# A change to a kernel

A Trainium2 kernel in raw Bass. Each change is traced through the code before it is run; then its result is given, and at the end why.

## The inputs

The reference program's inputs, by name, type and shape:

~~~text
x: float32 [8, 512, 512]
condB_theta: float32 [8]
condB_phi: float32 [8]
itok_B_34_63: int32 [8]
fside_Bx16xSxS_0: float32 [8, 16, 512, 512]
itok_B_0_15: int32 [8]
condB_dt: float32 [8]
mask_Bx1xSxS_bk0: bool [8, 1, 512, 512]
L1_cond_W_ada: float32 [512, 1024]
L1_cond_b_ada: float32 [1024]
L1_cond_Wq: float32 [512, 512]
L1_cond_bq: float32 [512]
L1_cond_Wk: float32 [512, 512]
L1_cond_bk: float32 [512]
L1_cond_Wv: float32 [512, 512]
L1_cond_bv: float32 [512]
L1_cond_Wo: float32 [512, 512]
L1_cond_bo: float32 [512]
L1_cond_W1: float32 [512, 2048]
L1_cond_b1: float32 [2048]
L1_cond_W2: float32 [2048, 512]
L1_cond_b2: float32 [512]
L1_cond_g2: float32 [512]
L1_cond_beta2: float32 [512]
L2_cond_down_W: float32 [128, 512]
L2_cond_down_b: float32 [128]
L2_cond_up_W: float32 [512, 128]
L2_cond_up_b: float32 [512]
L2_cond_expert_W: float32 [16, 128, 128]
L2_cond_expert_b: float32 [16, 128]
L2_cond_domain_emb: float32 [16, 128]
L2_cond_ln_gamma: float32 [512]
L2_cond_ln_beta: float32 [512]
L3_cond_A_grid: float32 [2, 512, 512]
L3_cond_B_grid: float32 [3, 512, 512]
~~~

## The kernel

This version passes the check below. Parts that the changes do not touch are left out, as marked.

~~~python
import math
from contextlib import ExitStack
import concourse.bass as bass
import concourse.mybir as mybir
from concourse.alu_op_type import AluOpType as ALU
ACT = mybir.ActivationFunctionType
F32 = mybir.dt.float32
F32R = mybir.dt.float32r
BF16 = mybir.dt.bfloat16
I32 = mybir.dt.int32
U8 = mybir.dt.uint8
P = 128
S = 512
D = 512
T = S // P
DT = D // P
HEADS = 16
DH = D // HEADS
GH = P // DH
GROUPS = HEADS // GH
STEPS = GROUPS * T
UNITS = STEPS * GH
# ... lines 23 to 30 left out
START = 1
# ... lines 32 to 43 left out
def setup(nc, a, cond_dram, bias_dram):
    B = a["x"].shape[0]
    with ExitStack() as ctx:
# ... lines 47 to 66 left out
        ps_t = ctx.enter_context(nc.psum_tensor("su_ps_t", [P, 512], F32))
        ps_c = ctx.enter_context(nc.psum_tensor("su_ps_c", [P, 2, 512], F32))
        ps_b = ctx.enter_context(nc.psum_tensor("su_ps_b", [P, 512], F32))
# ... lines 70 to 74 left out
        with nc.Block() as block:
# ... lines 76 to 95 left out
            def _(dve):
# ... lines 97 to 111 left out
                for part in (TWO_PI_A, TWO_PI_B, TWO_PI_C):
                    then(v.scalar_tensor_tensor(angle[:, :, :], turns[:, :, :], -part, angle[:, :, :], ALU.mult, ALU.add))
# ... lines 114 to 135 left out
            def _(pe):
                pe.wait_ge(ident_made, 1)
                pe.wait_ge(waved, 2)
                for t in range(DT):
                    last = nc.tensor.transpose(ps_t[:, t * B:(t + 1) * B], silu[:, t * P:(t + 1) * P], ident[0:B, 0:B])
                last.then_inc(turned, 1)
                pe.wait_ge(turned_out, 1)
                pe.wait_ge(wada_in, 16)
                for c in range(2):
                    for t in range(DT):
                        last = nc.tensor.matmul(ps_c[0:B, c, :], silu_t[:, t, :], w_ada[:, t, c * D:(c + 1) * D],
                                                start=(t == 0), stop=(t == DT - 1))
                last.then_inc(cond_mm, 1)
                pe.wait_ge(wo_in, 48)
                for t in range(DT):
                    last = nc.tensor.matmul(ps_b[:, :], bv[:, t:t + 1].to_broadcast([P, P]), wo[:, t, :],
                                            start=(t == 0), stop=(t == DT - 1))
                last.then_inc(bias_mm, 1)
def attention(nc, a, cond_dram, bias_dram, x1_dram):
    B = a["x"].shape[0]
    with ExitStack() as ctx:
        def sb(name, shape, dt=F32):
            return ctx.enter_context(nc.sbuf_tensor("at_" + name, shape, dt))
        def sem(name):
            return ctx.enter_context(nc.semaphore("at_" + name))
        def bank(name):
            return ctx.enter_context(nc.psum_tensor("at_" + name, [P, 512], F32))
        ident = sb("ident", [P, P])
        split = [[sb(f"{n}_{part}", [P, DT, D], F32R) for part in ("hi", "lo")] for n in ("wq", "wk", "wv")]
        wq, wk, wv = split
        wo = sb("wo", [P, DT, D])
        bq_raw, bq, bk = sb("bq_raw", [P, GROUPS]), sb("bq", [P, GROUPS]), sb("bk", [P, GROUPS])
        bo = sb("bo", [P, D])
        power, eps = sb("power", [P, T]), sb("eps", [P, T])
        x_in = sb("x_in", [P, T, D])
        cond = sb("cond", [P, COND])
        rot_a, rot_b = sb("rot_a", [P, D]), sb("rot_b", [P, D])
        stats = sb("stats", [P, T, 6])
        moments = sb("moments", [P, T, 2])
        rstd = sb("rstd", [P, T])
        xn = x_in
        residual = sb("residual", [P, T, D])
        mask_in = sb("mask_in", [P, T, S], U8)
        masked_add = sb("masked_add", [P, T, S], BF16)
        xt = [sb(f"xt_{part}", [P, DT, S], F32R) for part in ("hi", "lo")]
        v_sb = sb("v_sb", [P, T, D])
        q_parts = [sb(f"q_{part}", [P, S], F32R) for part in ("hi", "lo")]
        k_parts = [sb(f"k_{part}", [P, S], F32R) for part in ("hi", "lo")]
        KR = 3 * DH
        q_stack = [sb(f"q_stack{i}", [KR, GH, S], F32R) for i in range(2)]
        k_stack = [sb(f"k_stack{i}", [KR, GH, S], F32R) for i in range(2)]
        RING = 8
        passed = ctx.enter_context(nc.semaphore("at_passed"))
        probs = [sb(f"probs{i}", [P, S]) for i in range(RING)]
        probs_t = [sb(f"probs_t{i}", [P, GH, T, P]) for i in range(2)]
        neg_max = [sb(f"neg_max{i}", [P, GH]) for i in range(2)]
        sums = [sb(f"sums{i}", [P, GH]) for i in range(2)]
        spoilt = [sb(f"spoilt{i}", [P, GH]) for i in range(2)]
        recip = [sb(f"recip{i}", [P, GH]) for i in range(2)]
        recip_b = [sb(f"recip_b{i}", [P, P]) for i in range(2)]
        ctx_t = sb("ctx_t", [P, GROUPS, S])
        ps_s = [bank(f"ps_s{i}") for i in range(2)]
        ps_p = [bank(f"ps_p{i}") for i in range(2)]
        ps_x = [bank(f"ps_x{i}") for i in range(2)]
        ps_m = [bank(f"ps_m{i}") for i in range(2)]
        weights_in, zeroed, ident_made, consts = sem("weights_in"), sem("zeroed"), sem("ident_made"), sem("consts")
        x_landed, cond_landed, mask_landed = sem("x_landed"), sem("cond_landed"), sem("mask_landed")
        bias_landed = [sem(f"bias_landed{i}") for i in range(RING)]
        mask_made, bias_masked = sem("mask_made"), sem("bias_masked")
        norm_chain, rstd_made, xn_ready, residual_made = sem("norm_chain"), sem("rstd_made"), sem("xn_ready"), sem("residual_made")
        mod_chain = sem("mod_chain")
        rounded, weights_split = sem("rounded"), sem("weights_split")
        stacked = [sem(f"stacked{i}") for i in range(2)]
        job_filled = [sem(f"job_filled{i}") for i in range(2)]
        job_taken = [sem(f"job_taken{i}") for i in range(2)]
        scores_ready, scores_biased, probs_ready = sem("scores_ready"), sem("scores_biased"), sem("probs_ready")
        probs_turned = sem("probs_turned")
        turned_taken = [sem(f"turned_taken{i}") for i in range(2)]
        recip_made, recip_ready, recip_spread, recip_copied = sem("recip_made"), sem("recip_ready"), sem("recip_spread"), sem("recip_copied")
        spoil_chain = sem("spoil_chain")
        ctx_ready, ctx_taken, x1_made, x1_stored = sem("ctx_ready"), sem("ctx_taken"), sem("x1_made"), sem("x1_stored")
        JOB_V, JOB_X = 0, T + 2 * (GROUPS - 1)
        JOB_O = [JOB_X + DT + k for k in (0, 2, 4, 5)]
        JOB_Q0, JOB_K0 = JOB_X + DT + 1, JOB_X + DT + 3
        JOBS = T + 2 * GROUPS + DT + T
        NJ = JOBS // 2
        BEFORE = JOB_X // 2
        BEHIND = (3, 1)
        PARTS = DT + 2 * GROUPS
        PART_X, PART_Q0 = 2 * (GROUPS - 1), 2 * (GROUPS - 1) + DT
        TURN, TAKE, CONTEXT, SPREAD = 3, 4, 9, 12
        STACKS = 16 * 3 * GH
        MOD = 2 * T
        NORM = 8 + 3 * T
        bias_dram_tiles = a["fside_Bx16xSxS_0"].rearrange("b h (p t) k -> b h t p k", t=T)
        def job_q(g):
            return T + 2 * (g - 1)
# ... lines 233 to 239 stand in the diff
        with nc.Block() as block:
            @block.sync
            def _(sp):
                for counted in job_taken:
                    sp.sem_inc(counted, BEFORE)
                for counted in [*job_taken, *turned_taken, *stacked, x1_stored, mod_chain, norm_chain]:
                    sp.sem_inc(counted, START)
                def next_inputs(n):
                    sp.dma_start(x_in[:, :, :], a["x"][n].rearrange("(p t) d -> p t d", t=T)).then_inc(x_landed, 16)
                    sp.dma_start(cond[:, :], cond_dram[n].partition_broadcast(P)).then_inc(cond_landed, 16)
                    sp.dma_start(mask_in[:, :, :], a["mask_Bx1xSxS_bk0"][n, 0].rearrange("(p t) k -> p t k", t=T)).then_inc(mask_landed, 16)
                def stack(b, g, which, first, last):
                    parts, out, order = ((q_parts, q_stack, (0, 0, 1)), (k_parts, k_stack, (0, 1, 0)))[which]
                    if first == 0:
                        job = job_q(g) + which if g else (JOB_Q0, JOB_K0)[which]
                        sp.wait_ge(job_taken[job % 2], START + filled(b if g else b - 1, job))
                        apart(sp, passed)
                    for copy in range(first, last):
                        h, row = copy // 3, copy % 3
                        part = order[row]
                        sp.dma_start(out[g % 2][row * DH:(row + 1) * DH, h, :].bitcast(F32),
                                     parts[part][h * DH:(h + 1) * DH, :].bitcast(F32)).then_inc(stacked[which], 16)
                next_inputs(0)
                for w, n in ((residual, "Wq"), (ctx_t, "Wk"), (v_sb, "Wv"), (wo, "Wo")):
                    sp.dma_start(w[:, :, :], a["L1_cond_" + n].rearrange("(t p) n -> p t n", p=P)).then_inc(weights_in, 16)
                sp.dma_start(bq_raw[:, :], a["L1_cond_bq"].rearrange("(t p) -> p t", p=P), allow_slow_non_contiguous=True).then_inc(weights_in, 16)
                sp.dma_start(bk[:, :], a["L1_cond_bk"].rearrange("(t p) -> p t", p=P), allow_slow_non_contiguous=True).then_inc(weights_in, 16)
                sp.dma_start(bo[:, :], bias_dram).then_inc(weights_in, 16)
                with sp.Fori(0, B) as b:
                    following = sp.snap((b + 1) % B)
                    for u in range(UNITS):
                        s, h = u // GH, u % GH
                        if u == RING:
# ... lines 273 to 279 stand in the diff
                            sp.wait_ge(residual_made, T * b + T)
                            apart(sp, passed)
                            sp.wait_ge(mask_made, b + 1)
                            apart(sp, passed)
                            next_inputs(following)
                        sp.wait_ge(probs_turned, UNITS * b + u + 1)
                        apart(sp, passed)
                        sp.dma_start(probs[u % RING][:, :], bias_dram_tiles[b, (s // T) * GH + h, s % T]).then_inc(bias_landed[u % RING], 16)
                sp.wait_ge(x1_stored, START + 16 * B)
            @block.gpsimd
            def _(pool):
                g_ = nc.gpsimd
                identity(nc, pool, ident, zeroed).then_inc(ident_made, 1)
                g_.memset(power[:, :], -0.5).then_inc(ident_made, 1)
                g_.memset(eps[:, :], EPS).then_inc(ident_made, 1)
                def inverse_deviation(n):
                    pool.wait_ge(norm_chain, START + NORM * n + 8 + 2 * T)
                    pool.wait_ge(mod_chain, START + MOD * n)
                    g_.tensor_tensor(rstd[:, :], moments[:, :, 1], eps[:, :], ALU.add).then_inc(mod_chain, 1)
                    pool.wait_ge(mod_chain, START + MOD * n + 1)
                    g_.tensor_tensor(rstd[:, :], rstd[:, :], power[:, :], ALU.pow).then_inc(rstd_made, 1)
                def modulate(n, t):
                    if t == 0:
                        pool.wait_ge(norm_chain, START + NORM * n + NORM)
                        pool.wait_ge(rstd_made, n + 1)
                    g_.tensor_tensor(xn[:, t, :], xn[:, t, :], cond[:, 0:D], ALU.mult).then_inc(mod_chain, 1)
                    pool.wait_ge(mod_chain, START + MOD * n + 2 + 2 * t)
                    g_.tensor_tensor(xn[:, t, :], xn[:, t, :], cond[:, D:2 * D],
                                     ALU.add).then_inc(xn_ready if t == T - 1 else mod_chain, 1)
                def mask_unit(b, u):
                    if u == 0:
                        pool.wait_ge(mask_made, b + 1)
                    pool.wait_ge(bias_landed[u % RING], 16 * (UNITS // RING) * b + 16 * (u // RING + 1))
                    g_.tensor_tensor(probs[u % RING][:, :], probs[u % RING][:, :], masked_add[:, (u // GH) % T, :],
                                     ALU.add).then_inc(bias_masked, 1)
                def residual_of(b, t):
                    if t == 0:
                        pool.wait_ge(x1_stored, START + 16 * b)
                    g_.tensor_tensor(residual[:, t, :], xn[:, t, :], bo[:, :], ALU.add).then_inc(residual_made, 1)
                pool.wait_ge(ident_made, 3)
                inverse_deviation(0)
                for t in range(T):
                    modulate(0, t)
                pool.wait_ge(weights_in, 16 * 7)
                pool.wait_ge(weights_split, 6)
                with pool.Fori(0, B) as b:
                    for u in range(UNITS):
                        mask_unit(b, u)
                        if 6 <= u < 6 + T:
                            residual_of(b, u - 6)
                        if u == 30:
                            inverse_deviation(b + 1)
                        if u >= 43 and (u - 43) % 3 == 0 and (u - 43) // 3 < T:
                            modulate(b + 1, (u - 43) // 3)
            def norm_steps(dve, v, n):
                k = [0]
                def link(ins):
                    ins.then_inc(norm_chain, 1)
                    k[0] += 1
                def ready():
                    dve.wait_ge(norm_chain, START + NORM * n + k[0])
                x4 = x_in[:, :, :].rearrange("p t (f c) -> p (t f) c", c=4)
                y4 = xn[:, :, :].rearrange("p t (f c) -> p (t f) c", c=4)
                sin, cos = cond[:, 2 * D:2 * D + 2], cond[:, 2 * D + 2:2 * D + 4]
                for c in range(2):
                    first, second = x4[:, :, 2 * c], x4[:, :, 2 * c + 1]
                    ready()
                    if c == 0:
                        dve.wait_ge(x_landed, 16 * n + 16)
                        dve.wait_ge(cond_landed, 16 * n + 16)
                    link(v.tensor_scalar(rot_a[:, :], second, sin[:, c:c + 1], None, ALU.mult))
                    yield
                    link(v.tensor_scalar(rot_b[:, :], first, sin[:, c:c + 1], None, ALU.mult))
                    yield
                    ready()
                    link(v.scalar_tensor_tensor(y4[:, :, 2 * c], first, cos[:, c:c + 1], rot_a[:, :], ALU.mult, ALU.add))
                    yield
                    link(v.scalar_tensor_tensor(y4[:, :, 2 * c + 1], second, cos[:, c:c + 1], rot_b[:, :], ALU.mult, ALU.subtract))
                    yield
                ready()
# ... lines 360 to 375 left out
            def _(dve):
# ... lines 377 to 384 left out
                for k, (raw, (hi, lo)) in enumerate(zip((residual, ctx_t, v_sb), split)):
                    v.tensor_copy(hi[:, :, :], raw[:, :, :]).then_inc(weights_split, 1)
                    dve.wait_ge(weights_split, 2 * k + 1)
                    v.tensor_tensor(lo[:, :, :], raw[:, :, :], hi[:, :, :].bitcast(F32), ALU.subtract).then_inc(weights_split, 1)
                dve.wait_ge(weights_split, 6)
                def take_job(b, job, out, add=None):
                    i = job % 2
                    dve.wait_ge(job_filled[i], filled(b, job))
                    if add is not None:
                        v.tensor_tensor(out, ps_m[i][:, :], add, ALU.add).then_inc(job_taken[i], 1)
                    else:
                        v.tensor_copy(out, ps_m[i][:, :]).then_inc(job_taken[i], 1)
                def take_rest(b, job, part, hi, lo, bias=None):
                    dve.wait_ge(rounded, PARTS * b + DT + 2 + part + 1)
                    i = job % 2
                    if bias is None:
                        v.tensor_tensor(lo, ps_m[i][:, :], hi.bitcast(F32), ALU.subtract).then_inc(job_taken[i], 1)
                    else:
                        v.scalar_tensor_tensor(lo, ps_m[i][:, :], bias, hi.bitcast(F32), ALU.add,
                                               ALU.subtract).then_inc(job_taken[i], 1)
                def rest_q(b, g):
                    take_rest(b, job_q(g), 2 * g - 2, q_parts[0][:, :], q_parts[1][:, :], bq[:, g:g + 1])
                def rest_k(b, g):
                    take_rest(b, job_q(g) + 1, 2 * g - 1, k_parts[0][:, :], k_parts[1][:, :], bk[:, g:g + 1])
                def rest_of_next(b, n):
                    if n < DT:
                        take_rest(b, JOB_X + n, PART_X + n, xt[0][:, n, :], xt[1][:, n, :])
                    elif n == DT:
                        take_rest(b, JOB_Q0, PART_Q0, q_parts[0][:, :], q_parts[1][:, :], bq[:, 0:1])
                    else:
                        take_rest(b, JOB_K0, PART_Q0 + 1, k_parts[0][:, :], k_parts[1][:, :], bk[:, 0:1])
                def bias_and_max(b, u):
                    s, h = u // GH, u % GH
                    dve.wait_ge(scores_ready, UNITS * b + u + 1)
                    dve.wait_ge(bias_masked, UNITS * b + u + 1)
                    apart(dve, passed)
                    tile = probs[u % RING][:, :].rearrange("p (k t) -> p t k", t=T)
                    v.tensor_tensor_reduce(tile, ps_s[u % 2][:, :].rearrange("p (t k) -> p t k", t=T), tile,
                                           -1.0, 3.0e38, ALU.add, ALU.min,
                                           neg_max[s % 2][:, h:h + 1]).then_inc(scores_biased, 1)
                def take_turned(b, u):
                    s, h = u // GH, u % GH
                    dve.wait_ge(probs_turned, UNITS * b + u + 1 + RING)
                    if h == 1:
                        dve.wait_ge(ctx_ready, STEPS * b + s + 1)
                    v.tensor_copy(probs_t[s % 2][:, h, :, :].rearrange("p t k -> p (t k)"),
                                  ps_p[u % 2][:, :]).then_inc(turned_taken[u % 2], 1)
                def reciprocal(b, s):
                    dve.wait_ge(probs_ready, UNITS * b + GH * (s + 1))
                    i = s % 2
                    n = 3 * (STEPS * b + s)
                    v.tensor_scalar(spoilt[i][:, :], neg_max[i][:, :], 1.0e10, None, ALU.mult).then_inc(recip_made, 1)
                    v.reciprocal(recip[i][:, :], sums[i][:, :]).then_inc(recip_made, 1)
                    dve.wait_ge(recip_made, n + 2)
                    v.scalar_tensor_tensor(spoilt[i][:, :], neg_max[i][:, :], 1.0e10, spoilt[i][:, :],
                                           ALU.mult, ALU.subtract).then_inc(recip_made, 1)
                    dve.wait_ge(recip_made, n + 3)
                    v.tensor_tensor(recip[i][:, :], recip[i][:, :], spoilt[i][:, :], ALU.add).then_inc(recip_ready, 1)
                def take_ctx(b, s):
                    g, t = s // T, s % T
                    dve.wait_ge(recip_copied, STEPS * b + s + 1)
                    v.tensor_tensor(ctx_t[:, g, t * P:(t + 1) * P], ps_x[s % 2][:, 0:P], recip_b[s % 2][:, :],
                                    ALU.mult).then_inc(ctx_taken, 1)
                def make_mask(n):
                    dve.wait_ge(mask_landed, 16 * n + 16)
                    v.tensor_scalar(masked_add[:, :, :], mask_in[:, :, :], MASKED, None, ALU.mult).then_inc(mask_made, 1)
                make_mask(0)
                for n in range(DT + 2):
                    rest_of_next(-1, n)
                for i in range(2):
                    dve.wait_ge(job_taken[i], START + NJ - BEHIND[i])
                    dve.sem_inc(job_taken[i], BEHIND[i])
                with dve.Fori(0, B) as b:
                    for t in (1, 3):
                        take_job(b, JOB_V + t, v_sb[:, t, :])
                    norm = None
                    for t in range(slot_o(T - 1) + 2):
                        if 0 <= t - TAKE < UNITS and (t - TAKE) % 2:
                            take_turned(b, t - TAKE)
                        if t < UNITS:
                            bias_and_max(b, t)
# ... lines 466 to 474 stand in the diff
                        if t == 14:
                            norm = norm_steps(dve, v, b + 1)
                        if norm:
                            next(norm, None)
                        if t == UNITS:
                            dve.wait_ge(bias_masked, UNITS * b + UNITS)
                            make_mask(b + 1)
                        for n, slot in enumerate([*range(SLOT_X, SLOT_X + DT), SLOT_Q0, SLOT_K0]):
                            if t == slot + 1:
                                rest_of_next(b, n)
                        for j in range(T):
                            if t == slot_o(j) + 1:
                                dve.wait_ge(residual_made, T * b + T)
                                take_job(b, JOB_O[j], residual[:, j, :], add=residual[:, j, :])
            @block.scalar
            def _(act):
                def take_job(b, job, out):
                    i = job % 2
                    act.wait_ge(job_filled[i], filled(b, job))
                    nc.scalar.copy(out, ps_m[i][:, :]).then_inc(job_taken[i], 1)
                def round_job(b, job, out, bias=0.0):
                    i = job % 2
                    act.wait_ge(job_filled[i], filled(b, job))
                    nc.scalar.activation(out, ps_m[i][:, :], ACT.Identity, bias=bias).then_inc(rounded, 1)
                def round_q(b, g):
                    act.wait_ge(stacked[0], START + STACKS * (GROUPS * b + g))
                    round_job(b, job_q(g), q_parts[0][:, :], bq[:, g:g + 1])
                def round_k(b, g):
                    act.wait_ge(stacked[1], START + STACKS * (GROUPS * b + g))
                    round_job(b, job_q(g) + 1, k_parts[0][:, :], bk[:, g:g + 1])
                def round_next(b, n):
                    if n < DT:
                        round_job(b, JOB_X + n, xt[0][:, n, :])
                    elif n == DT:
                        act.wait_ge(stacked[0], START + STACKS * GROUPS * (b + 1))
                        round_job(b, JOB_Q0, q_parts[0][:, :], bq[:, 0:1])
                    else:
                        act.wait_ge(stacked[1], START + STACKS * GROUPS * (b + 1))
                        round_job(b, JOB_K0, k_parts[0][:, :], bk[:, 0:1])
                def exponent(b, u):
                    s, h = u // GH, u % GH
                    act.wait_ge(scores_biased, UNITS * b + u + 1)
                    tile = probs[u % RING][:, :]
                    nc.scalar.activation(tile, tile, ACT.Exp, scale=-1.0, bias=neg_max[s % 2][:, h:h + 1],
                                         accum_out=sums[s % 2][:, h:h + 1]).then_inc(probs_ready, 1)
                def take_turned(b, u):
                    s, h = u // GH, u % GH
                    act.wait_ge(probs_turned, UNITS * b + u + 1 + RING)
                    if h == 0:
                        act.wait_ge(ctx_ready, STEPS * b + s + 1)
                    nc.scalar.copy(probs_t[s % 2][:, h, :, :].rearrange("p t k -> p (t k)"),
                                   ps_p[u % 2][:, :]).then_inc(turned_taken[u % 2], 1)
                def copy_recip(b, s):
                    act.wait_ge(recip_spread, STEPS * b + s + 1)
                    act.wait_ge(ctx_taken, STEPS * b + s + 1)
                    nc.scalar.copy(recip_b[s % 2][:, :], ps_x[s % 2][:, P:2 * P]).then_inc(recip_copied, 1)
                act.wait_ge(consts, 1)
                for n in range(DT + 2):
                    round_next(-1, n)
                with act.Fori(0, B) as b:
                    for t in (0, 2):
                        take_job(b, JOB_V + t, v_sb[:, t, :])
                    for t in range(slot_o(T - 1) + 1):
                        if 0 <= t - TAKE < UNITS and (t - TAKE) % 2 == 0:
                            take_turned(b, t - TAKE)
# ... lines 540 to 548 stand in the diff
                                round_next(b, n)
                        if t >= SPREAD + 1 and (t - SPREAD - 1) % GH == 0 and (t - SPREAD - 1) // GH < STEPS:
                            copy_recip(b, (t - SPREAD - 1) // GH)
                    for i in range(2):
                        act.wait_ge(job_taken[i], START + NJ * (b + 1) + NJ)
# ... lines 554 to 571 stand in the diff
                    if s % T == 0 and h == 0:
                        for i in range(2):
                            pe.wait_ge(stacked[i], START + STACKS * (GROUPS * b + g + 1))
                    if u >= 2:
                        pe.wait_ge(scores_biased, UNITS * b + u - 1)
                    nc.tensor.matmul(ps_s[u % 2][:, :], q_stack[g % 2][:, h, t * P:(t + 1) * P], k_stack[g % 2][:, h, :],
                                     start=True, stop=True).then_inc(scores_ready, 1)
                def turn(b, u):
                    s, h = u // GH, u % GH
                    pe.wait_ge(probs_ready, UNITS * b + u + 1)
                    pe.wait_ge(turned_taken[u % 2], START + (UNITS // 2) * b + u // 2)
                    for t in range(T):
                        last = nc.tensor.transpose(ps_p[u % 2][:, t * P:(t + 1) * P],
                                                   probs[u % RING][:, t:S:T], ident[:, :])
                    last.then_inc(probs_turned, 1)
                def context(b, s, t):
                    g = s // T
                    if t == 0:
                        for i in range(2):
                            pe.wait_ge(turned_taken[i], START + (UNITS // 2) * b + 2 * s + 2)
                        pe.wait_ge(ctx_taken, STEPS * b + s + 1)
                    for h in range(GH):
                        col = g * P + h * DH
                        last = nc.tensor.matmul(ps_x[s % 2][h * DH:(h + 1) * DH, 0:P], v_sb[:, t, col:col + DH],
                                                probs_t[s % 2][:, h, t, :], start=(t == 0), stop=(t == T - 1))
                    if t < T - 1:
                        return
                    last.then_inc(ctx_ready, 1)
                    pe.wait_ge(recip_ready, STEPS * b + s + 1)
                    for h in range(GH):
                        last = nc.tensor.matmul(ps_x[s % 2][h * DH:(h + 1) * DH, P:2 * P],
                                                recip[s % 2][:, h:h + 1].to_broadcast([P, DH]), ident[:, :],
                                                start=True, stop=True)
                    last.then_inc(recip_spread, 1)
                def turn_x(b, t):
                    i = t % 2
                    if t == 0:
                        pe.wait_ge(xn_ready, b + 2)
                    pe.wait_ge(job_taken[i], START + NJ * (b + 1) + (JOB_X + t) // 2)
                    for j in range(T):
                        last = nc.tensor.transpose(ps_m[i][:, j * P:(j + 1) * P], xn[:, j, t * P:(t + 1) * P], ident[:, :])
                    last.then_inc(job_filled[i], 1)
                def first_group(b, which):
                    if which == 0:
                        for i in range(2):
                            pe.wait_ge(job_taken[i], START + NJ * (b + 1) + (JOB_X + DT) // 2)
                    project(b, (wq, wk)[which], (JOB_Q0, JOB_K0)[which], 0)
                pe.wait_ge(weights_in, 16 * 7)
                pe.wait_ge(weights_split, 6)
                pe.wait_ge(ident_made, 3)
                pe.sem_inc(probs_turned, RING)
                pe.sem_inc(ctx_ready, 2)
                for i in range(2):
                    pe.sem_inc(job_filled[i], BEFORE)
                for t in range(DT):
                    turn_x(-1, t)
                first_group(-1, 0)
                first_group(-1, 1)
                for i in range(2):
                    pe.wait_ge(job_filled[i], NJ - BEHIND[i])
                    pe.sem_inc(job_filled[i], BEHIND[i])
                with pe.Fori(0, B) as b:
                    for j in range(T):
                        job(b, JOB_V + j, [pair for t in range(DT)
                                           for pair in parts(xt, (slice(None), t, slice(j * P, (j + 1) * P)),
                                                             wv, (slice(None), t, slice(None)))])
                    for t in range(slot_o(T - 1) + 1):
                        if t < UNITS:
                            scores(b, t)
                        if 0 <= t - TURN < UNITS:
                            turn(b, t - TURN)
                        s, part = (t - CONTEXT) // GH, (t - CONTEXT) % GH
# ... lines 644 to 653 stand in the diff
                            first_group(b, 0)
                        if t == SLOT_K0:
                            first_group(b, 1)
                        for j in range(T):
                            if t == slot_o(j):
                                pe.wait_ge(ctx_taken, STEPS * b + STEPS - T + j + 1 + 2)
                                job(b, JOB_O[j], [(ctx_t[:, g, j * P:(j + 1) * P], wo[:, g, :]) for g in range(GROUPS)])
def feed_forward(nc, a, x1_dram, y_dram):
    B = a["x"].shape[0]
    with ExitStack() as ctx:
        def sb(name, shape, dt=F32):
            return ctx.enter_context(nc.sbuf_tensor("ff_" + name, shape, dt))
        def sem(name):
            return ctx.enter_context(nc.semaphore("ff_" + name))
        def bank(name):
            return ctx.enter_context(nc.psum_tensor("ff_" + name, [P, 512], F32))
        ident = sb("ident", [P, P])
        w1, w2 = sb("w1", [P, DT, FF]), sb("w2", [P, FT, D])
        b1 = sb("b1", [P, FT])
        b2, g2, beta2 = sb("b2", [P, D]), sb("g2", [P, DT]), sb("beta2", [P, DT])
        down, down_t, down_b = sb("down", [P, D]), sb("down_t", [P, DT, ADP]), sb("down_b", [P, 1])
        up, up_t, up_b = sb("up", [P, DT, ADP]), sb("up_t", [P, D]), sb("up_b", [P, D])
        experts, experts_t = sb("experts", [P, EXPERTS, ADP]), sb("experts_t", [P, EXPERTS, ADP])
        gamma, beta = sb("gamma", [P, D]), sb("beta", [P, D])
        ids, id_col = sb("ids", [P, EXPERTS]), sb("id_col", [EXPERTS, 1])
        expert_b, expert_e = sb("expert_b", [EXPERTS, ADP]), sb("expert_e", [EXPERTS, ADP])
        dom_i, dom, dom_in = sb("dom_i", [P, B], I32), sb("dom", [P, B]), sb("dom_in", [P, B])
        valid = sb("valid", [P, B])
        pick = sb("pick", [P, B, EXPERTS + 1])
        pick_e, pick_b = sb("pick_e", [EXPERTS, B]), sb("pick_b", [EXPERTS, B])
        shift_all = sb("shift_all", [P, B])
        pick_now, shift_now = sb("pick_now", [P, EXPERTS + 1]), sb("shift_now", [P, 1])
        expert = [sb(f"expert{i}", [P, ADP]) for i in range(2)]
        power, eps = sb("power", [P, T]), sb("eps", [P, T])
        x1 = sb("x1", [P, T, D])
        hidden = sb("hidden", [P, T, D])
        stats, moments, rstd = sb("stats", [P, T, 6]), sb("moments", [P, T, 2]), sb("rstd", [P, T])
        ht = sb("ht", [P, DT, S])
        act_t = sb("act_t", [P, FT, S])
        x2 = sb("x2", [P, T, D])
        x2t = sb("x2t", [P, DT, S])
        low, mixed = sb("low", [P, S]), sb("mixed", [P, S])
        y = sb("y", [P, T, D])
        stats_y, moments_y, rstd_y = sb("stats_y", [P, T, 6]), sb("moments_y", [P, T, 2]), sb("rstd_y", [P, T])
        ps = [bank(f"ps{i}") for i in range(4)]
        weights_in, zeroed, ident_made = sem("weights_in"), sem("zeroed"), sem("ident_made")
        pick_chain, picked, consts = sem("pick_chain"), sem("picked"), sem("consts")
        setup_mm, setup_taken = sem("setup_mm"), sem("setup_taken")
        x1_landed, norm_chain, rstd_made, hidden_ready = sem("x1_landed"), sem("norm_chain"), sem("rstd_made"), sem("hidden_ready")
        filled = [sem(f"filled{i}") for i in range(4)]
        taken = [sem(f"taken{i}") for i in range(4)]
        x1_base, expert_chain = sem("x1_base"), sem("expert_chain")
        x2_base, y_chain, rstd_y_made, y_ready, y_stored = sem("x2_base"), sem("y_chain"), sem("rstd_y_made"), sem("y_ready"), sem("y_stored")
        passed = sem("passed")
        eps_chain, gamma_done = sem("eps_chain"), sem("gamma_done")
        JOB_H, JOB_1, JOB_2, JOB_X = 0, DT, DT + FT, DT + FT + T
        JOB_DOWN = JOB_X + DT
        JOB_MIX, JOB_UP = JOB_DOWN + 1, JOB_DOWN + 2
        JOBS = JOB_UP + T
        JOBS += -JOBS % 4
        NJ = JOBS // 4
        EMPTY = range(JOB_UP + T, JOBS)
        NORM = 3 * T
        Y_NORM = 3 * T
        WEIGHTS = 16
        with nc.Block() as block:
            @block.sync
            def _(sp):
                for counted in [*taken, y_stored, x2_base]:
                    sp.sem_inc(counted, START)
                def load(out, array, **how):
                    sp.dma_start(out, array, **how).then_inc(weights_in, 16)
                sp.dma_start(x1[:, :, :], x1_dram[0].rearrange("(p t) d -> p t d", t=T)).then_inc(x1_landed, 16)
                load(down[:, :], a["L2_cond_down_W"])
                load(up[:, :, :], a["L2_cond_up_W"].rearrange("(t p) n -> p t n", p=P))
                load(experts[:, :, :], a["L2_cond_expert_W"].rearrange("e o i -> o e i"))
                load(dom_i[:, :], a["itok_B_0_15"].partition_broadcast(P))
                load(ids[:, :], a["expert_ids"].partition_broadcast(P))
                load(id_col[:, :], a["expert_ids"].rearrange("(e o) -> e o", o=1))
                load(expert_b[:, :], a["L2_cond_expert_b"])
# ... lines 734 to 750 left out
                sp.wait_ge(y_stored, START + 16 * B)
                sp.wait_ge(x1_landed, 16 * B + 16)
            @block.gpsimd
            def _(pool):
# ... lines 755 to 765 left out
                def base_of_x2(b):
                    pool.wait_ge(norm_chain, NORM * b + NORM)
                    pool.wait_ge(x2_base, START + b)
                    pool.wait_ge(taken[(JOB_UP + T - 1) % 4], START + NJ * b)
# ... lines 770 to 773 left out
                with pool.Fori(0, B) as b:
                    base_of_x2(b)
                    inverse_deviation(2 * b + 2, rstd, moments, norm_chain, NORM * b + NORM + 2 * T, rstd_made)
                    pool.wait_ge(filled[(JOB_X + DT - 1) % 4], NJ * b + (JOB_X + DT - 1) // 4 + 1)
# ... lines 778 to 799 left out
            def _(dve):
# ... lines 801 to 830 left out
                with dve.Fori(0, B) as b:
                    def take(job):
                        dve.wait_ge(filled[job % 4], NJ * b + job // 4 + 1)
# ... lines 834 to 850 left out
                    for i in range(4):
                        dve.wait_ge(filled[i], NJ * b + 1)
# ... lines 853 to 859 left out
                    dve.wait_ge(x2_base, START + b + 1)
                    dve.wait_ge(y_stored, START + 16 * b)
                    for t in range(T):
                        v.tensor_tensor(y[:, t, :], take(JOB_UP + t), x2[:, t, :], ALU.add).then_inc(taken[(JOB_UP + t) % 4], 1)
                    for t in range(T):
                        dve.wait_ge(taken[(JOB_UP + t) % 4], START + NJ * b + (JOB_UP + t) // 4 + 1)
# ... lines 866 to 868 left out
                    for job in EMPTY:
                        dve.wait_ge(filled[job % 4], NJ * b + job // 4 + 1)
                        dve.sem_inc(taken[job % 4], 1)
            @block.scalar
            def _(act):
                act.wait_ge(weights_in, 16 * WEIGHTS)
                with act.Fori(0, B) as b:
                    def take(job):
                        act.wait_ge(filled[job % 4], NJ * b + job // 4 + 1)
# ... lines 878 to 889 left out
            def _(pe):
                pe.wait_ge(weights_in, 16 * WEIGHTS)
                pe.wait_ge(ident_made, 1)
                for k in range(6):
                    if k >= 4:
                        pe.wait_ge(setup_taken, k - 3)
                    for i in range(4):
                        source = down[:, i * P:(i + 1) * P] if k == 0 else up[:, i, :] if k == 1 else experts[:, 4 * (k - 2) + i, :]
                        last = nc.tensor.transpose(ps[k % 4][:, i * P:(i + 1) * P], source, ident[:, :])
                    last.then_inc(setup_mm, 1)
# ... lines 900 to 905 left out
                with pe.Fori(0, B) as b:
                    def free(job):
                        pe.wait_ge(taken[job % 4], START + NJ * b + job // 4)
                    def until_taken(job, n):
                        for k in range(max(job, job + n - 4), job + n):
                            pe.wait_ge(taken[k % 4], START + NJ * b + k // 4 + 1)
                    def product(job, pairs):
                        free(job)
                        for k, (lhs, rhs) in enumerate(pairs):
                            last = nc.tensor.matmul(ps[job % 4][:, :], lhs, rhs, start=(k == 0), stop=(k == len(pairs) - 1))
                        last.then_inc(filled[job % 4], 1)
                    def turn(job, source):
                        for t in range(DT):
                            free(job + t)
                            for j in range(T):
                                last = nc.tensor.transpose(ps[(job + t) % 4][:, j * P:(j + 1) * P],
                                                           source[:, j, t * P:(t + 1) * P], ident[:, :])
                            last.then_inc(filled[(job + t) % 4], 1)
# ... lines 924 to 944 left out
def stencil(nc, a, y_dram, edge_dram, ghost_dram, out_dram):
    B = a["x"].shape[0]
    W = D + 2
    with ExitStack() as ctx:
# ... lines 949 to 963 left out
        cols = sb("cols", [P, T, 2, W])
# ... lines 965 to 978 left out
        with nc.Block() as block:
            @block.sync
            def _(sp):
                for counted in [batch_done, stored, dve_chain]:
                    sp.sem_inc(counted, START)
# ... lines 984 to 989 left out
                with sp.Fori(0, B) as b:
                    sp.wait_ge(batch_done, START + b)
# ... lines 992 to 1010 left out
                    sp.wait_ge(batch_done, START + b + 1)
                    apart(sp, passed)
                    sp.dma_start(out_dram[b].rearrange("(p t) d -> p t d", t=T), total[:, :, :]).then_inc(stored, 16)
                sp.wait_ge(stored, START + 16 * B)
            @block.gpsimd
            def _(pool):
                g_ = nc.gpsimd
                pool.wait_ge(grids_made, 1)
                with pool.Fori(0, B) as b:
                    pool.wait_ge(f_landed, 16 * b + 16)
                    pool.wait_ge(batch_done, START + b)
                    g_.tensor_tensor(cols[:, :, 0, 1:D + 1], grid_rt[:, :, :], f[:, :, :], ALU.mult).then_inc(cols_made, 1)
                    g_.tensor_tensor(cols[:, :, 1, 1:D + 1], grid_lf[:, :, :], f[:, :, :], ALU.mult).then_inc(cols_made, 1)
# ... lines 1024 to 1026 left out
                    g_.tensor_tensor(side[:, :, :], cols[:, :, 0, 2:W], side[:, :, :], ALU.subtract).then_inc(pool_chain, 1)
                    pool.wait_ge(pool_chain, b + 1)
                    g_.tensor_tensor(side[:, :, :], cols[:, :, 1, 0:D], side[:, :, :], ALU.add).then_inc(side_made, 1)
            @block.vector
            def _(dve):
# ... lines 1032 to 1039 left out
                for k, (minus, plus) in enumerate(((grid_up, grid_dn), (grid_rt, grid_lf))):
# ... lines 1041 to 1047 left out
                with dve.Fori(0, B) as b:
# ... lines 1049 to 1052 left out
                    def ready():
                        dve.wait_ge(dve_chain, START + LINKS * b + k[0])
                    dve.wait_ge(f_landed, 16 * b + 16)
                    dve.wait_ge(stored, START + 16 * b)
# ... lines 1057 to 1074 left out
                    for c, (out, first) in enumerate(((0, 1), (D + 1, D + 1 - T))):
                        link(v.tensor_tensor(col_p[:, :, :, :], cols[:, :, :, first:first + T],
# ... lines 1077 to 1079 left out
                        v.tensor_reduce(cols[:, :, 1 - c, out], col_p[:, :, :, :], mybir.AxisListType.XY,
# ... lines 1081 to 1101 left out
                    dve.wait_ge(batch_done, START + b + 1)
# ... lines 1103 to 1117 left out
def program(nc, a, out_dram):
    B = a["x"].shape[0]
# ... lines 1120 to 1141 left out
~~~

## The check

Each version is built for the chip and then run in the instruction-level simulator with its race detector on. The run must end, and the outputs must be finite and agree with the reference within bounds. A version can fail by a data race, a semaphore race, a deadlock, NaN or inf, wrong values, a read of memory that it has not written, or a refusal by the build. The simulator fills memory that was never written with NaN and refuses most reads of bytes that still belong to an earlier tile.

## Change 1, to the kernel above

~~~diff
--- before.py
+++ after.py
@@ -233,7 +233,7 @@
         def filled(b, n):
             return NJ * (b + 1) + n // 2 + 1
         def slot_q(g):
-            return (g - 1) * T * GH
+            return max((g - 1) * T * GH - 3, 0)
         def slot_o(j):
             return (STEPS - T + j) * GH + SPREAD + 3
         SLOT_X, SLOT_Q0, SLOT_K0 = slot_o(0) - 6, slot_o(0) + 1, slot_o(1) + 1
@@ -273,7 +273,7 @@
                             stack(b, 0, 0, 0, 3 * GH)
                             stack(b, 0, 1, 0, 3 * GH)
                         for g in range(1, GROUPS):
-                            k = 2 * (u - slot_q(g) - RING)
+                            k = 2 * (u - slot_q(g) - RING - 3)
                             if 0 <= k < 6 * GH:
                                 stack(b, g, k // (3 * GH), k % (3 * GH), k % (3 * GH) + 2)
                         if u == 16:
@@ -466,9 +466,9 @@
                         if t - 3 >= 0 and t - 3 < UNITS and (t - 3) % GH == GH - 1:
                             reciprocal(b, (t - 3) // GH)
                         for g in range(1, GROUPS):
-                            if t == slot_q(g) + 1:
+                            if t == slot_q(g) + 4:
                                 rest_q(b, g)
-                            if t == slot_q(g) + 1 + GH:
+                            if t == slot_q(g) + 8:
                                 rest_k(b, g)
                         if t >= SPREAD + 1 and (t - SPREAD - 1) % GH == 0 and (t - SPREAD - 1) // GH < STEPS:
                             take_ctx(b, (t - SPREAD - 1) // GH)
@@ -540,9 +540,9 @@
                         if t < UNITS:
                             exponent(b, t)
                         for g in range(1, GROUPS):
-                            if t == slot_q(g) + 1:
+                            if t == slot_q(g) + 4:
                                 round_q(b, g)
-                            if t == slot_q(g) + 1 + GH:
+                            if t == slot_q(g) + 8:
                                 round_k(b, g)
                         for n, slot in enumerate([*range(SLOT_X, SLOT_X + DT), SLOT_Q0, SLOT_K0]):
                             if t == slot + 1:
@@ -554,18 +554,23 @@
                     act.dma_start(x1_dram[b].rearrange("(p t) d -> p t d", t=T), residual[:, :, :]).then_inc(x1_stored, 16)
             @block.tensor
             def _(pe):
-                def job(b, n, products):
+                def job(b, n, products, quarters=range(4)):
                     i = n % 2
-                    pe.wait_ge(job_taken[i], START + NJ * (b + 1) + n // 2)
-                    for k, (lhs, rhs) in enumerate(products):
+                    if quarters[0] == 0:
+                        pe.wait_ge(job_taken[i], START + NJ * (b + 1) + n // 2)
+                    share = len(products) // 4
+                    for k in range(share * quarters[0], share * (quarters[-1] + 1)):
+                        lhs, rhs = products[k]
                         last = nc.tensor.matmul(ps_m[i][:, :], lhs, rhs, start=(k == 0), stop=(k == len(products) - 1))
-                    last.then_inc(job_filled[i], 1)
+                    if quarters[-1] == 3:
+                        last.then_inc(job_filled[i], 1)
                 def parts(left, l_at, right, r_at):
                     return [(left[i][l_at], right[j][r_at]) for i, j in ((0, 0), (0, 1), (1, 0))]
-                def project(b, w, n, g):
+                def project(b, w, n, g, quarters=range(4)):
                     cols = slice(g * P, (g + 1) * P)
                     job(b, n, [pair for t in range(DT)
-                               for pair in parts(w, (slice(None), t, cols), xt, (slice(None), t, slice(None)))])
+                               for pair in parts(w, (slice(None), t, cols), xt, (slice(None), t, slice(None)))],
+                        quarters)
                 def scores(b, u):
                     s, h = u // GH, u % GH
                     g, t = s // T, s % T
@@ -644,10 +649,11 @@
                         if 0 <= s < STEPS:
                             context(b, s, part)
                         for g in range(1, GROUPS):
-                            if t == slot_q(g):
-                                project(b, wq, job_q(g), g)
-                            if t == slot_q(g) + GH:
-                                project(b, wk, job_q(g) + 1, g)
+                            part = t - slot_q(g)
+                            if 0 <= part < 4:
+                                project(b, wq, job_q(g), g, [part])
+                            if 4 <= part < 8:
+                                project(b, wk, job_q(g) + 1, g, [part - 4])
                         if SLOT_X <= t < SLOT_X + DT:
                             turn_x(b, t - SLOT_X)
                         if t == SLOT_Q0:
~~~

### Trace

1. Hunks in order.
- `slot_q(g)` becomes `max((g - 1) * T * GH - 3, 0)`. It places the group projections.
- The sync queue's stack index becomes `k = 2 * (u - slot_q(g) - RING - 3)`. It governs the DMAs from `q_parts`/`k_parts` into `q_stack`/`k_stack`, and the `stacked` semaphores.
- Vector: `rest_q` moves to slot+4 and `rest_k` to slot+8 (reads `ps_m`, increments `job_taken`).
- Scalar: `round_q` and `round_k` move to the same slots (reads `ps_m`, increments `rounded`).
- Tensor: `job` and `project` take `quarters`. The wait is only in quarter 0 and the increment only in quarter 3.
- Tensor loop: one quarter of Q in each of slots 0..3 and one quarter of K in each of slots 4..7, relative to `slot_q(g)`. The name `part` is reused.

2. Constants. T = 4, GH = 4, GROUPS = 4, STEPS = 16, UNITS = 64, RING = 8. JOB_X = 10, JOBS = 20, NJ = 10. STACKS = 16 * 3 * 4 = 192. `slot_q` was 0, 16, 32 for g = 1, 2, 3. It is now max(-3, 0) = 0, then 13, then 29. Group 1 is therefore not moved earlier, while groups 2 and 3 move by 3.

3. Does splitting a job break the accumulation? A project has 4 * 3 = 12 products, so `share` = 3. Quarter 0 runs k = 0..2, with `start` at k = 0. Quarter 3 runs k = 9..11, with `stop` at k = 11 and the increment on that matmul. Full jobs use `range(4)`: V has 12 products and covers 0..11, and an O job has 4 products, share 1, and covers 0..3. Between quarters the tensor queue writes `ps_s`, `ps_p` and `ps_x`, which are other banks. By the Trainium skill's PSUM page, a first matmul clears written-bits only in its own 2 KiB bank, so the partial sum in `ps_m[i]` survives.

4. Is `part` clobbered before use? `context(b, s, part)` runs before the `for g` loop, and `s, part` is reassigned at each t. No harm results.

5. Could another job enter a half-finished bank? For g = 1, Q is job 4 on bank 0 at t = 0..3, and K is job 5 on bank 1 at t = 4..7. For g = 2, job 6 runs at 13..16 and job 7 at 17..20. For g = 3, job 8 runs at 29..32 and job 9 at 33..36. The X jobs begin at t = 57. Each job is finished before the next one on its bank, and `pe.wait_ge(job_taken[i], START + NJ * (b + 1) + n // 2)` guards its first write.

6. Do the consumers come after the fill in an order that can progress? For g = 1, Q's last quarter is issued at tensor slot 3, and scalar `round_q` is in iteration 4, after `exponent(b, 4)`. That wants scores(4), which on the tensor queue need only `scores_biased` of unit 2. Vector `rest_q` in iteration 4 waits on `rounded`. K's last quarter is in slot 7 and its readers are in iteration 8. No loop is found here. `q_parts` overwriting is held by `act.wait_ge(stacked[0], START + STACKS * (GROUPS * b + g))`, which requires all of group 0's copies. The low part follows `rounded`.

7. Now the sync queue for g = 1: k = 2 * (u - 0 - 8 - 3) = 2 * (u - 11). The condition `0 <= k < 6 * GH` = 24 admits u = 11..22.
- u = 11: k = 0, Q copies 0 and 1. It waits for job 4 to be taken, which happens in vector iteration 4.
- u = 16: k = 10, Q copies 10 and 11.
- u = 17: k = 12, K copies 0 and 1. It waits for job 5 to be taken, in vector iteration 8.
- u = 22: k = 22, K copies 10 and 11, the last ones.
Under the old formula the range was u = 8..19.

8. Is u = 22 reachable before the tensor queue needs those copies? Each sync iteration ends with `sp.wait_ge(probs_turned, UNITS * b + u + 1)` before the bias DMA. Stacks of iteration 22 are thus issued after the wait of iteration 21. In batch 0 that is `probs_turned >= 22`. The tensor queue gives RING = 8 at the start through `pe.sem_inc(probs_turned, RING)`, and one per `turn`. 22 needs 14 turns, units 0..13.

9. When is unit 13 turned? `if 0 <= t - TURN < UNITS: turn(b, t - TURN)` with TURN = 3 gives t = 16. In iteration t = 16, `scores(b, t)` comes first on the same queue.

10. What does scores(0, 16) wait for? u = 16 gives s = 4, h = 0, g = 1, and `s % T == 0 and h == 0` holds. It executes `pe.wait_ge(stacked[i], START + STACKS * (GROUPS * b + g + 1))` = 1 + 192 * 2 = 385 for both i. For `stacked[1]`: START 1, group 0 gives 192, and group 1 copies 0..9 (through u = 21) give 160, a total of 353. The last 32 come only from the DMAs of sync iteration 22.

11. Can sync issue iteration 22 some other way? After turns 0..12 (t = 15), `probs_turned` is 8 + 13 = 21. Sync at u = 21 waits for 22. The tensor queue waits for 385 in front of turn(13). Only `turn` and the initial RING increment raise `probs_turned`, and only `stack` DMAs and the START increment raise `stacked`. The cycle is closed: tensor waits on sync, and sync waits on tensor.

12. Is the old schedule free of it, as a check of the counting? The last old stack was at u = 19, after the wait of u = 18 for 19, which is 11 turns, so unit 10 at t = 13, before t = 16. It progresses. The arithmetic agrees with the passing version, and three slots of delay are just too many.

13. Remaining groups. g = 2: stacks at u = 24..35. The last follows a wait for 35, unit 26, turned at t = 29, before scores(32). g = 3: u = 40..51. The last follows a wait for 51, unit 42, at t = 45, before scores(48). Only g = 1, where `max(..., 0)` clamps the slot while the `- 3` in k still applies, is caught.

14. Could a race be met earlier, before t = 16 of batch 0? `q_stack[1]` and `k_stack[1]` have no earlier reader in batch 0. The source parts are held by `job_taken` waits in `stack`, and `first == 0` occurs at both u = 11 and u = 17. Job 6's first quarters at t = 13..15 wait for job 4's take. No unordered access is seen in these prefixes.

15. Weighing. The cycle of steps 8 to 11 does not depend on timing, since it rests on program order of two queues and exact counts, and it arises in the first batch. The forecast is a deadlock at scores(0, 16), with the tensor queue waiting on `stacked[1]` and sync on `probs_turned`.

Verdict before the run: it deadlocks (chance of passing: 2 in 100).

### Result

The version deadlocked.

~~~text
DeadlockException: Deadlock detected!
simulate(): machine quiescent with 11 timeline(s) still parked — deadlock:
  Core 0: SP waits for PE, PE waits for SP.
  The program has branches, so an instruction said to be still to come may never run.
  Core 0: SP is stuck at I-467 (EventSemaphore, just before kernel.py:287): at_probs_turned (Sem147) is 21 and must be >= 22. PE I-2827 (Matmult, kernel.py:589) adds 1 on each pass of its loop, and PE is stuck in that loop at I-3042; 63 more instructions would add to it.
  Core 0: PE is stuck at I-3042 (RegisterAlu, just before kernel.py:582): at_stacked1 (Sem139) is 353 and must be >= 385. SP I-282 (DMACopy, kernel.py:260) adds 16 on each pass of its loop, and SP is stuck in that loop at I-467; 47 more instructions would add to it.
  Core 0: PL is stuck at I-1015 (TensorTensor, kernel.py:313): at_bias_landed5 (Sem126) is 32 and must be >= 48. SP I-241 (DMACopy, kernel.py:287) adds 16 on each pass of its loop, and SP is stuck in that loop at I-467; 7 more instructions would add to it.
  Core 0: ACT is stuck at I-2266 (TensorCopy, kernel.py:525
~~~

## Trying a fix

Steps 7 to 11 found it: SP at `at_probs_turned` 21 of 22 and PE at `at_stacked1` 353 of 385 are its closed cycle. A repair must issue group 1's copies by u = 19 and leave groups 2 and 3 at 24 and 40, so the copy index must drop the clamped `slot_q(g)`.

~~~diff
--- before.py
+++ after.py
@@ -274,5 +274,5 @@
                             stack(b, 0, 1, 0, 3 * GH)
                         for g in range(1, GROUPS):
-                            k = 2 * (u - slot_q(g) - RING - 3)
+                            k = 2 * (u - (g - 1) * T * GH - RING)
                             if 0 <= k < 6 * GH:
                                 stack(b, g, k // (3 * GH), k % (3 * GH), k % (3 * GH) + 2)
~~~

The copies fall at u = 8..19, 24..35 and 40..51. Group 1's last follow a wait for 19, met by turn(10) at t = 13, before scores(16). The new risk is that SP at u = 8 and u = 14 waits for jobs 4 and 5, taken in vector iterations 4 and 8. Those need biases 0..8 only, already issued by then, and group 0's copies, issued earlier. The quarters and their readers stay as the change placed them, so a second fault is unlikely. Chance of passing: 93 in 100.

The patched version passed the check.

The run confirms that the cycle is gone in the simulator; the patched version was not run on a chip. The patch cures the fault, keeps the quarters and gives up only group 1's later copies. "by u = 19" is too strict: u = 21 still follows turn(12) at t = 15. Nor must the repair drop the clamped `slot_q(g)` or leave groups 2 and 3 at 24 and 40: with 2 in place of 3 on that line, group 1's copies end at u = 21 and the others start at 23 and 39, which also meets the count (not run).

## Why change 1 failed

A wait that paces one queue by another's progress must be met by work which the other queue issues before it needs the first one's result. The rule comes from the code: program order on two queues plus exact counts. Before the change no slot was clamped, so the copies kept one distance from their group's first scores. The debugging page names unsatisfiable semaphore waits as a cause of hangs, so a chip would hang too (not run).

The trace in hindsight. The forecast was right, and steps 7 to 11 decided it. The result settles that the cycle of step 11 closes in batch 0. Step 13's claim that groups 2 and 3 escape is borne out by the patched version, which issues their copies in the same iterations; in the failing version they were not reached. The accumulation across quarters in step 3 is borne out for the simulator by the patched version, which keeps that split.

To carry over. When DMAs that feed a consumer are moved later in a queue paced by that same consumer's progress, count the last DMA's gate against the consumer's first need for it, separately for each group, above all for one whose slot a `max` clamps.
